# A change to a kernel

A Trainium2 kernel in raw Bass. Each change is traced through the code before it is run; then its result is given, and at the end why.

## The inputs

The reference program's inputs, by name, type and shape:

~~~text
x: float32 [8, 512, 512]
ctx_1024: float32 [8, 77, 512]
L0_ffn_w1: float32 [2048, 512]
L0_ffn_b1: float32 [2048]
L0_ffn_w2: float32 [512, 2048]
L0_ffn_b2: float32 [512]
~~~

## The kernel

This version passes the check below. Parts that the changes do not touch are left out, as marked.

~~~python
import concourse.bass as bass
from concourse import mybir
from concourse.alu_op_type import AluOpType as ALU
from contextlib import ExitStack
ACT = mybir.ActivationFunctionType
AX = mybir.AxisListType.X
F32 = mybir.dt.float32
BF16 = mybir.dt.bfloat16
P = 128
B, S, D = 8, 512, 512
T = 77
FF = 2048
Q = S // P
K = D // P
NF = FF // P
NT = B * Q
BIG = 1.0e30
EPS_LN = 1.0e-5
EPS_Q = 1.0e-8
MAGIC = 12582912.0
TWO23 = 8388608.0
C = P // B
CW = S // C + 1
SK = T + C - 1
RW = CW + 1
LAST = S - 1 - (C - 1) * CW
PAD = C * CW
DIAG = 40.0
OUT = 128.0
def constants(np):
    p = np.arange(P)
    c = RW - np.arange(RW, dtype=np.float32)
    step = np.eye(P) + np.where((p[:, None] // C == p[None, :] // C) & (p[:, None] == p[None, :] + 1), 1 / OUT, 0)
    first = np.where(p % C == 0, 0, BIG)
    begin = np.where(p % C == C - 1, RW - 1 - LAST, 0)
    return {
        "identity": np.eye(P, dtype=np.float32),
        "walk_step": step.astype(np.float32),
# ... lines 39 to 44 stand in the diff
            return stack.enter_context(nc.sbuf_tensor(name, shape, dt))
        def sem(name):
            return stack.enter_context(nc.semaphore(name))
        big = sb("big", [P, 4 * NF * S])
        xq_store = sb("xq_store", [P, NF * S])
        w1q_store = sb("w1q_store", [P, 2 * Q * S])
        w2q_store = sb("w2q_store", [P, 2 * Q * S])
        ctx_rows = sb("ctx_rows", [P, B, D])
        ybuf = sb("ybuf", [P, 4, 512])
        ident = sb("ident", [P, P])
        identb = sb("identb", [P, P], BF16)
# ... lines 56 to 71 stand in the diff
        aff = sb("aff", [P, 6, NF])
        qrow = sb("qrow", [1, 8])
        qsc = sb("qsc", [P, 2, 2])
        onesr = sb("onesr", [1, P])
        hmax = sb("hmax", [P, B * 4])
        x2_dram = nc.dram_tensor("x2_dram", (B, P, Q, D), F32, kind="Internal").ap()
        h_dram = nc.dram_tensor("h_dram", (4, P, NF * S), F32, kind="Internal").ap()
        cost_dram = nc.dram_tensor("cost_dram", (B, C * (SK + 1) * CW), F32, kind="Internal").ap()
        s2_dram = nc.dram_tensor("s2_dram", (K, P), F32, kind="Internal").ap()
        half = 2 * NF * S
        X = big[:, 0:half].rearrange("p (b q d) -> p b q d", b=B, q=Q)
        Y2T = big[:, half:2 * half].rearrange("p (b k s) -> p b k s", b=B, k=K)
        H = big[:, :].rearrange("p (n f s) -> p n f s", n=4, f=NF)
        o = half
        R = big[:, o:o + (SK + 2) * RW]
        o += (SK + 2) * RW
        M = big[:, o:o + SK * RW]
        o += SK * RW
        COST = big[:, o:o + SK * CW]
        o += SK * CW
        L = big[:, o:o + SK * RW]
        o += SK * RW
        F = big[:, o:o + SK * RW]
        o += SK * RW
        assert o <= 2 * half
        ctxT = F[:, 0:K * B * T].rearrange("p (k n) -> p k n", k=K)
        dist = [z[:, 0:4 * PAD].rearrange("p (n s) -> p n s", n=4) for z in (R, M)]
        bbw = R[:, 4 * PAD:4 * PAD + 2 * Q * T].rearrange("p (n q i) -> p n q i", n=2, q=Q)
        tail = big[:, 2 * half - 2048:2 * half]
        spans = [tail[0:T, 264 * n:264 * n + 264].bitcast(BF16) for n in range(2)]
        path = [tail[0:T, 528 + 528 * n:528 + 528 * n + PAD] for n in range(2)]
        RAW = xq_store[:, :].rearrange("p (n s) -> p n s", n=NF)
        XQ = xq_store[:, :].bitcast(BF16).rearrange("p (b k s) -> p b k s", b=B, k=K)
        HQ = xq_store[:, :].bitcast(BF16).rearrange("p (n f s) -> p n f s", n=2, f=NF)
        Y = w1q_store[:, :].rearrange("p (n q d) -> p n q d", n=2, q=Q)
        YT = w2q_store[:, :].rearrange("p (n k s) -> p n k s", n=2, k=K)
        W1 = w1q_store[:, :].bitcast(BF16).rearrange("p (k f) -> p k f", k=K)
        W2 = w2q_store[:, :].bitcast(BF16).rearrange("p (f d) -> p f d", f=NF)
        XB = w1q_store[:, :].rearrange("p (n q d) -> p n q d", n=2, q=Q)
        s2row = ctx_rows[:, 0, :]
        b2row = ctx_rows[:, 1, :]
        brow = [ctx_rows[:, 2 + n, :] for n in range(6)]
# ... lines 114 to 119 stand in the diff
        s_raw = [sem(f"s_raw{n}") for n in range(3)]
        s_zero = sem("s_zero")
        s_gz = sem("s_gz")
        s_gw = [sem(f"s_gw{n}") for n in range(2)]
        s_cost = sem("s_cost")
        s_tiny = sem("s_tiny")
        s_wmax = sem("s_wmax")
        s_ctp = sem("s_ctp")
        s_ctc = sem("s_ctc")
        s_var = sem("s_var")
        s_sd = sem("s_sd")
        s_y = sem("s_y")
        s_ytp = sem("s_ytp")
        s_ytc = sem("s_ytc")
        s_bb = sem("s_bb")
        s_d = sem("s_d")
        s_d2 = sem("s_d2")
        s_s0 = sem("s_s0")
        s_rc = sem("s_rc")
        s_c = sem("s_c")
        s_v = sem("s_v")
        s_wt = sem("s_wt")
        s_wq = sem("s_wq")
        s_wtp = sem("s_wtp")
        s_wtc = sem("s_wtc")
        s_dp = sem("s_dp")
# ... lines 146 to 151 left out
        s_ex = sem("s_ex")
        s_x2 = sem("s_x2")
        s_nb = sem("s_nb")
        s_y2 = sem("s_y2")
# ... lines 156 to 176 left out
        s_o = sem("s_o")
        s_sum = sem("s_sum")
        s_out = [sem(f"s_out{n}") for n in range(2)]
        s_s2w = sem("s_s2w")
        s_s2r = sem("s_s2r")
        s_b1 = sem("s_b1")
        s_rows = sem("s_rows")
        block = stack.enter_context(nc.Block())
        x_v = x.rearrange("b (q p) d -> b p q d", p=P)
        out_v = out.rearrange("b (q p) d -> b p q d", p=P)
        w1_v = w1.rearrange("(n p) d -> p n d", p=P)
        w2_v = w2.rearrange("(n p) (h f) -> p n h f", p=P, h=4)
# ... lines 189 to 205 stand in the diff
            sp.wait_ge(s_zero, 1)
            for b in range(B):
                sp.dma_start(cost_dram[b, 0:C * SK * CW].rearrange("(c t) -> c t", c=C),
                             COST[C * b:C * b + C, :]).then_inc(s_gz, 16)
            sp.dma_start(cost_dram[:, C * SK * CW:].rearrange("b (o n) -> (b o) n", o=1),
                         COST[0:B, 0:C * CW]).then_inc(s_gz, 16)
            sp.wait_ge(s_gz, 16 * (B + 1))
            for b in range(B):
                sp.wait_ge(s_c, b + 1)
                skewed = cost_dram[b].rearrange("(c z) -> c z", c=C)[:, 0:T * CW]
                sp.dma_start(skewed.rearrange("c (i j) -> i c j", j=CW),
                             dist[b % 2][0:T, 3, :].rearrange("i (c j) -> i c j", j=CW)).then_inc(s_gw[b % 2], 16)
            for n in range(2):
                sp.wait_ge(s_gw[n], 16 * B // 2)
            for b in range(B):
                sp.dma_start(COST[C * b:C * b + C, :],
                             cost_dram[b, 0:C * SK * CW].rearrange("(c t) -> c t", c=C)).then_inc(s_cost, 16)
            sp.wait_ge(s_wq, NF)
            sp.dma_start(RAW.rearrange("p (n h) s -> p n h s", n=4), w2_v).then_inc(s_raw[2], 16)
            for b in range(B):
                sp.wait_ge(s_x2, (b + 1) * Q)
                sp.dma_start(x2_dram[b], X[:, b, :, :]).then_inc(s_spill, 16)
            sp.wait_ge(s_s2w, 16)
            sp.wait_ge(s_ex, B * Q)
            sp.dma_start(s2row, s2_dram.rearrange("n (o p) -> o (n p)", o=1).broadcast_to([P, D])).then_inc(s_s2r, 16)
            sp.dma_start(brow[0], b2.rearrange("(o n) -> o n", o=1).broadcast_to([P, D])).then_inc(s_s2r, 16)
            for n in range(4):
                for g in range(4):
                    sp.wait_ge(s_h, n * NF + 4 * g + 4)
                    sp.dma_start(h_dram[n, :, g * 2048:g * 2048 + 2048],
                                 H[:, n, 4 * g:4 * g + 4, :]).then_inc(s_hsp[n], 16)
            for i in range(B):
                if i == 0:
                    sp.wait_ge(s_spill, 16 * B)
                    sp.wait_ge(s_l1, B * NF)
# ... lines 241 to 257 left out
        @block.gpsimd
        def _(pool):
            g = nc.gpsimd
            g.memset(COST, 0.0).then_inc(s_zero, 1)
            g.memset(tiny[:, :], 1e-30).then_inc(s_tiny, 1)
            g.memset(onesr[:, :], 1.0).then_inc(s_tiny, 1)
            g.memset(magic[:, :], MAGIC).then_inc(s_tiny, 1)
            for n in range(2):
                g.memset(dist[n][0:T, 3, S:PAD], BIG).then_inc(s_tiny, 1)
            pool.wait_ge(s_const, 64)
            g.tensor_copy(identb[:, :], ident[:, :]).then_inc(s_tiny, 1)
            g.tensor_copy(walk[:, :], ybuf[:, 0, 0:P]).then_inc(s_tiny, 1)
# ... lines 270 to 287 stand in the diff
                    pool.wait_ge(s_ex, Q * (b - 1))
                g.tensor_tensor(path[b % 2], spans[0], spans[1], ALU.mult).then_inc(s_path, 1)
            pool.wait_ge(s_rows, 1)
            for i in range(B):
                pool.wait_ge(s_xb[i % 2], 16 * (i // 2 + 1))
                for q in range(Q):
                    g.tensor_tensor(XB[:, i % 2, q, :], XB[:, i % 2, q, :], b2row, ALU.add).then_inc(s_xbb, 1)
                for q in range(Q):
                    n = i * Q + q
                    pool.wait_ge(s_xbb, n + 1)
                    pool.wait_ge(s_o, n + 1)
                    g.tensor_tensor(XB[:, i % 2, q, :], XB[:, i % 2, q, :], ybuf[:, q, :], ALU.add).then_inc(s_sum, 1)
        @block.scalar
        def _(act):
            a = nc.scalar
            ID = ACT.Identity
            for n in range(2 * K):
# ... lines 305 to 313 stand in the diff
                if b >= 2:
                    act.wait_ge(s_c, b - 1)
                a.activation(t[:, 0, 0:S], bank[4 + b % 2][0:T, :], ACT.Relu, bias=aa[0:T, b:b + 1],
# ... lines 317 to 342 stand in the diff
                m = n - 2
                if m >= 0:
                    act.wait_ge(s_wtp, m + 1)
                    src = bank[m % 2][:, 0:256].bitcast(BF16).rearrange("p (k f) -> p k f", k=4)
                    if m < NF:
                        dst = W1[:, :, m * P:m * P + P]
                    else:
                        dt_, h = (m - NF) // 4, (m - NF) % 4
                        dst = W2[:, 4 * h:4 * h + 4, dt_ * P:dt_ * P + P]
# ... lines 352 to 366 stand in the diff
            def tokens_up(b):
                a.activation(Y2T[:, b, :, :], Y2T[:, b, :, :], ID, bias=magic[:, :],
                             scale=qsc[:, 0, 1:2]).then_inc(s_xt, 1)
            act.wait_ge(s_qs, 1)
            act.wait_ge(s_y2c, B * K)
            for b in range(B):
                tokens_up(b)
            act.wait_ge(s_aff, 1)
            act.wait_ge(s_spill, 16 * B)
            for n in range(B):
                if n == 2:
                    act.wait_ge(s_xq, B)
                for f in range(NF):
                    if n >= 4 and f == 0:
                        act.wait_ge(s_hsp[n - 4], 64)
                    act.wait_ge(s_l1, n * NF + f + 1)
                    if n >= 4 and f % 4 == 0:
                        act.wait_ge(s_hm, (n - 4) * 4 + f // 4 + 1)
                    a.activation(H[:, n % 4, f, :], bank[f % 8][:, :], ACT.Relu, bias=aff[:, 1, f:f + 1],
                                 scale=aff[:, 0, f:f + 1]).then_inc(s_h, 1)
            act.wait_ge(s_qs, 2)
            for i in range(B):
                for g in range(4):
                    if i >= 4:
                        act.wait_ge(s_hre[i - 4], 64)
                    a.activation(H[:, i % 4, 4 * g:4 * g + 4, :], H[:, i % 4, 4 * g:4 * g + 4, :], ID,
                                 bias=magic[:, :], scale=qsc[:, 1, 1:2]).then_inc(s_ht, 1)
        @block.vector
        def _(dve):
            v = nc.vector
            chain = [0]
            def link(ins):
# ... lines 399 to 466 stand in the diff
            for n in range(2):
# ... lines 468 to 475 stand in the diff
            for t in range(SK):
# ... lines 477 to 514 stand in the diff
            link(v.tensor_scalar(wcodes[:, 1, :], wcodes[:, 0, :], DIAG + 0.5, -DIAG, ALU.is_ge, ALU.mult))
            link(v.tensor_tensor(wcodes[:, 2, :], wcodes[:, 0, :], wcodes[:, 1, :], ALU.add))
            link(v.tensor_scalar(wcodes[:, 1, :], walked[:, :], DIAG + 0.5, -DIAG - 1, ALU.is_ge, ALU.mult))
            v.tensor_tensor(wcodes[:, 3, :], walked[:, :], wcodes[:, 1, :], ALU.add).then_inc(s_dsk, 1)
            dve.wait_ge(s_dskp, 1)
            link(v.tensor_copy(span[0:T, :, :], bank[7][0:T, 0:2 * P].rearrange("p (n c) -> p n c", n=2)))
            def on_path(b):
                c3 = codes[0:T, 1:RW].unsqueeze(1).broadcast_to([T, C, CW])
                sp3 = span[0:T, :, :].rearrange("p n (c b) -> p n b c", b=B)
                if b >= 1:
                    dve.wait_ge(s_path, b)
                for n, op in ((0, ALU.is_ge), (1, ALU.is_le)):
                    ins = v.tensor_tensor(spans[n].rearrange("p (c j) -> p c j", c=C), c3,
# ... lines 528 to 550 stand in the diff
                link(v.tensor_reduce(qrow[:, 0:1], bank[7][0:1, 0:P], AX, ALU.max))
                link(v.tensor_scalar(qrow[:, 1:2], qrow[:, 0:1], EPS_Q, 1.0 / 255.0, ALU.max, ALU.mult))
                v.reciprocal(qrow[:, 2:3], qrow[:, 1:2]).then_inc(s_qr, 1)
                dve.wait_ge(s_qb, n + 1)
                v.tensor_copy(qsc[:, n, :], bank[6][:, 0:2]).then_inc(s_qs, 1)
                dve.wait_ge(s_qs, n + 1)
            def on_grid(dst, bias, scale, t):
                link(v.reciprocal(t[0], scale))
                link(v.tensor_tensor(t[0], bias, t[0], ALU.mult))
                link(v.scalar_tensor_tensor(out=t[1], in0=t[0], scalar=-1.0, in1=t[0], op0=ALU.mult, op1=ALU.max))
                link(v.tensor_scalar(t[2], t[1], TWO23, TWO23, ALU.add, ALU.subtract))
                link(v.tensor_tensor(t[3], t[1], t[2], ALU.subtract))
                link(v.scalar_tensor_tensor(out=t[3], in0=t[1], scalar=TWO23, in1=t[3], op0=ALU.is_ge, op1=ALU.mult))
                link(v.tensor_tensor(t[2], t[2], t[3], ALU.add))
                link(v.tensor_scalar(t[0], t[0], 0.0, 2.0, ALU.is_ge, ALU.mult))
                link(v.scalar_tensor_tensor(out=t[2], in0=t[0], scalar=-1.0, in1=t[2], op0=ALU.add, op1=ALU.mult))
                v.tensor_tensor(dst, t[2], scale, ALU.mult).then_inc(s_aff if dst is not b2row else s_rows, 1)
            step_size(0, ymax[:, 0:NT])
            def tokens_down(b):
                dve.wait_ge(s_xt, b + 1)
                v.tensor_scalar(XQ[:, b, :, :], Y2T[:, b, :, :], MAGIC, 0.0, ALU.subtract, ALU.max).then_inc(s_xq, 1)
            dve.wait_ge(s_wtp, 2 * NF)
            tokens_down(0)
            link(v.tensor_scalar(aff[:, 0, :], wsc[:, 1, 0:NF], qsc[:, 0, 0:1], None, ALU.mult))
# ... lines 575 to 578 left out
            for n in range(B * 4):
                dve.wait_ge(s_h, 4 * n + 4)
                tb, g = n // 4, n % 4
                v.tensor_reduce(hmax[:, n:n + 1], H[:, tb % 4, 4 * g:4 * g + 4, :].rearrange("p f s -> p (f s)"), AX,
# ... lines 583 to 586 left out
            def hidden(i):
                for g in range(4):
# ... lines 589 to 591 left out
                    v.tensor_scalar(HQ[:, i % 2, 4 * g:4 * g + 4, :], H[:, i % 4, 4 * g:4 * g + 4, :], MAGIC, 255.0,
                                    ALU.subtract, ALU.min).then_inc(s_hq, 1)
            hidden(0)
            link(v.tensor_scalar(s2row, s2row, qsc[:, 1, 0:1], None, ALU.mult))
            on_grid(b2row, brow[0], s2row, brow[1:5])
            for i in range(B):
                if i + 1 < B:
                    hidden(i + 1)
                for q in range(Q):
# ... lines 601 to 604 left out
                    v.tensor_tensor(ybuf[:, q, :], bank[n % 4][:, :], s2row, ALU.mult).then_inc(s_o, 1)
        @block.tensor
        def _(pe):
            t = nc.tensor
            pe.wait_ge(s_ctx, 16)
            pe.wait_ge(s_const, 64)
            for n in range(2 * K):
# ... lines 612 to 614 left out
                for j in range(4):
                    last = t.transpose(bank[n % 4][:, T * j:T * j + T],
                                       ctx_rows[0:T, 4 * h + j, k * P:k * P + P], ident[0:T, 0:T])
                last.then_inc(s_ctp, 1)
            def turn(b):
                for k in range(K):
                    if b == 0 and k == 0:
                        pe.wait_ge(s_ctc, 2 * K)
                    if b >= 1:
                        pe.wait_ge(s_ytc, (b - 1) * K + k + 1)
                    for q in range(Q):
                        if k == 0:
                            pe.wait_ge(s_y, b * Q + q + 1)
                        last = t.transpose(bank[k][:, q * P:q * P + P], Y[:, b % 2, q, k * P:k * P + P], ident[:, :])
                    last.then_inc(s_ytp, 1)
            def distances(b):
                d = bank[4 + b % 2][0:T, :]
# ... lines 632 to 638 stand in the diff
                    last = t.matmul(d[:, q * P:q * P + P], bbw[:, b % 2, q, :], ident[:, :], start=False,
                                    stop=(q == Q - 1))
                last.then_inc(s_d, 1)
            for b in range(B):
                turn(b)
# ... lines 644 to 663 stand in the diff
                    last = t.matmul(bank[7][0:T, n * P + c * B:n * P + c * B + B], wcodes[:, 2 + n, c:c + T],
                                    identb[:, c:c + C * (B - 1) + 1:C], start=True, stop=True)
            last.then_inc(s_dskp, 1)
            def gather(b):
                pe.wait_ge(s_path, b + 1)
                for q in range(Q):
                    n = b * Q + q
                    if n == 0:
                        pe.wait_ge(s_d2, B)
                    if n >= 2:
                        pe.wait_ge(s_x2, n - 1)
                    t.matmul(bank[4 + n % 4][:, :], path[b % 2][:, q * P:q * P + P], ctx_rows[0:T, b, :],
                             start=True, stop=True).then_inc(s_ex, 1)
            def turn2(b):
                for k in range(K):
                    if b == 0 and k == 0:
                        pe.wait_ge(s_wtc, 2 * NF)
                    if b >= 1:
                        pe.wait_ge(s_y2c, (b - 1) * K + k + 1)
                    for q in range(Q):
                        if k == 0:
                            pe.wait_ge(s_y2, b * Q + q + 1)
                        last = t.transpose(bank[k][:, q * P:q * P + P], ybuf[:, q, k * P:k * P + P], ident[:, :])
                    last.then_inc(s_y2p, 1)
# ... lines 688 to 692 left out
            def spread(n):
                pe.wait_ge(s_mx, n + 1)
                t.transpose(bank[7][0:1, 0:P], ymax[:, NT + n:NT + n + 1], ident[:, :]).then_inc(s_mxp, 1)
                pe.wait_ge(s_qr, n + 1)
                t.matmul(bank[6][:, 0:2], onesr[:, :], qrow[:, 1:3], start=True, stop=True).then_inc(s_qb, 1)
            pe.wait_ge(s_x2, B * Q)
            spread(0)
            pe.wait_ge(s_qs, 1)
            pe.wait_ge(s_y2c, B * K)
            for b in range(B):
                pe.wait_ge(s_xq, b + 1)
                for f in range(NF):
                    n = b * NF + f
                    if n >= 8:
                        pe.wait_ge(s_h, n - 7)
                    for k in range(K):
                        last = t.matmul(bank[f % 8][:, :], W1[:, k, f * P:f * P + P], XQ[:, b, k, :],
                                        start=(k == 0), stop=(k == K - 1))
                    last.then_inc(s_l1, 1)
            pe.wait_ge(s_h, B * NF)
            spread(1)
            for i in range(B):
                for q in range(Q):
# ... lines 716 to 718 left out
                    for f in range(NF):
                        if q == 0 and f % 4 == 0:
                            pe.wait_ge(s_hq, 4 * i + f // 4 + 1)
                        last = t.matmul(bank[n % 4][:, :], HQ[:, i % 2, f, q * P:q * P + P], W2[:, f, :],
                                        start=(f == 0), stop=(f == NF - 1))
                    last.then_inc(s_l2, 1)
_INS = ["x", "ctx_1024", "L0_ffn_w1", "L0_ffn_b1", "L0_ffn_w2", "L0_ffn_b2"]
def kernel(**inputs):
# ... lines 727 to 737 left out
    out = nc.dram_tensor("out_0", (B, S, D), F32, kind="ExternalOutput").ap()
# ... lines 739 to 741 left out
~~~

## The check

Each version is built for the chip and then run in the instruction-level simulator with its race detector on. The run must end, and the outputs must be finite and agree with the reference within bounds. A version can fail by a data race, a semaphore race, a deadlock, NaN or inf, wrong values, a read of memory that it has not written, or a refusal by the build. The simulator fills memory that was never written with NaN and refuses most reads of bytes that still belong to an earlier tile.

## Change 1, to the kernel above

~~~diff
--- before.py
+++ after.py
@@ -39,6 +39,9 @@
         "codes": np.broadcast_to(np.concatenate([c, c + DIAG]), (P, 2 * RW)).astype(np.float32).copy(),
         "ends": np.stack([first, begin], 1).astype(np.float32),
     }
+WB = 8
+RECIP_BITS = float(0x7EF311C3)
+I32 = mybir.dt.int32
 def build(nc, x, ctx_in, w1, b1, w2, b2, identity, walk_step, codes_in, ends_in, out):
     with ExitStack() as stack:
         def sb(name, shape, dt=F32):
@@ -56,16 +59,17 @@
         walk = sb("walk", [P, P], BF16)
         codes = sb("codes", [P, 2 * RW])
         ends = sb("ends", [P, 2])
-        stats = sb("stats", [P, Q, 6])
-        mv = sb("mv", [P, Q, 2])
-        small = sb("small", [P, 8, Q])
+        stats = sb("stats", [P, 2, Q, 6])
+        mv = sb("mv", [P, 2, Q, 2])
+        small = sb("small", [P, 2, 7, Q])
         aa = sb("aa", [P, B])
         tiny = sb("tiny", [P, 1])
         magic = sb("magic", [P, 1])
         walked = sb("walked", [P, SK], BF16)
         wcodes = sb("wcodes", [P, 4, SK], BF16)
         span = sb("span", [P, 2, P])
-        rmax = sb("rmax", [P, Q])
+        rmax = sb("rmax", [P, 2, Q])
+        part = sb("part", [P, 8])
         ymax = sb("ymax", [P, NT + 4])
         wsc = sb("wsc", [P, 3, 20])
         bcol = sb("bcol", [P, NF])
@@ -114,6 +118,13 @@
         wqb = ybuf[:, :, :].rearrange("p n s -> p (n s)").bitcast(BF16).rearrange("p (n s) -> p n s", n=8)
         bank = [stack.enter_context(nc.psum_tensor(f"bank{n}", [P, 512], F32)) for n in range(8)]
         s_dve = sem("s_dve")
+        s_way = sem("s_way")
+        s_w2m = sem("s_w2m")
+        s_small = sem("s_small")
+        s_stat = sem("s_stat")
+        s_aa = sem("s_aa")
+        s_sq = sem("s_sq")
+        s_e = sem("s_e")
         s_const = sem("s_const")
         s_ctx = sem("s_ctx")
         s_x = [sem(f"s_xin{b}") for b in range(B)]
@@ -189,17 +200,17 @@
         order = [4, 5, 6, 7, 0, 1, 2, 3]
         @block.sync
         def _(sp):
-            sp.dma_start(ctx_rows[0:T, :, :], ctx_in.rearrange("b i d -> i b d")).then_inc(s_ctx, 16)
+            sp.dma_start(X[:, 0, :, :], x_v[0]).then_inc(s_x[0], 16)
             for dst, src in ((ident[:, :], identity), (ybuf[:, 0, 0:P], walk_step), (codes[:, :], codes_in),
                              (ends[:, :], ends_in)):
                 sp.dma_start(dst, src).then_inc(s_const, 16)
-            sp.dma_start(X[:, 0, :, :], x_v[0]).then_inc(s_x[0], 16)
-            sp.dma_start(RAW.rearrange("p (n h) s -> p n h s", n=4), w2_v).then_inc(s_raw[0], 16)
-            for b in range(1, 4):
+            sp.dma_start(ctx_rows[0:T, :, :], ctx_in.rearrange("b i d -> i b d")).then_inc(s_ctx, 16)
+            for b in range(1, 3):
                 sp.dma_start(X[:, b, :, :], x_v[b]).then_inc(s_x[b], 16)
-            sp.wait_ge(s_wmax, 1)
-            sp.dma_start(RAW, w1_v).then_inc(s_raw[1], 16)
-            for b in range(4, B):
+            for n in range(2):
+                sp.dma_start(RAW[:, 8 * n:8 * n + 8, :], w1_v[:, 8 * n:8 * n + 8, :]).then_inc(s_raw[n], 16)
+                sp.dma_start(X[:, 3 + n, :, :], x_v[3 + n]).then_inc(s_x[3 + n], 16)
+            for b in range(5, B):
                 sp.dma_start(X[:, b, :, :], x_v[b]).then_inc(s_x[b], 16)
             with nc.allow_non_contiguous_dma(reason="2048 words, off the critical path"):
                 sp.dma_start(bcol[:, :], b1.rearrange("(n p) -> p n", p=P)).then_inc(s_b1, 16)
@@ -270,18 +281,17 @@
             pool.wait_ge(s_tiny, 7)
             for b in range(B):
                 t = dist[b % 2][0:T]
+                pool.wait_ge(s_sq, b + 1)
+                g.tensor_tensor(t[:, 2, 0:S], t[:, 0, 0:S], t[:, 2, 0:S], ALU.subtract).then_inc(s_v, 1)
+                pool.wait_ge(s_v, b + 1)
                 pool.wait_ge(s_rc, b + 1)
-                g.tensor_tensor(t[:, 2, 0:S], t[:, 0, 0:S], t[:, 2, 0:S], ALU.mult).then_inc(s_v, 1)
-                pool.wait_ge(s_v, b + 1)
-                if b >= 2:
-                    pool.wait_ge(s_gw[b % 2], 16 * (b // 2))
-                g.tensor_tensor(t[:, 3, 0:S], t[:, 1, 0:S], t[:, 2, 0:S], ALU.add).then_inc(s_c, 1)
+                g.tensor_tensor(t[:, 2, 0:S], t[:, 2, 0:S], t[:, 3, 0:S], ALU.mult).then_inc(s_e, 1)
             for n in range(2 * NF):
                 pool.wait_ge(s_wt, n + 1)
                 if n >= 8:
                     pool.wait_ge(s_wtp, n - 7)
-                g.tensor_scalar(wqb[:, n % 8, :], RAW[:, n % NF, :], MAGIC, 127.0, ALU.subtract,
-                                ALU.min).then_inc(s_wq, 1)
+                g.tensor_scalar(wqb[:, n % 8, :], RAW[:, n % NF, :], -MAGIC, 1.0, ALU.add,
+                                ALU.mult).then_inc(s_wq, 1)
             for b in range(B):
                 pool.wait_ge(s_ab, b + 1)
                 if b >= 2:
@@ -305,9 +315,9 @@
                 act.wait_ge(s_ctp, n + 1)
                 k, h = n // 2, n % 2
                 a.activation(ctxT[:, k, 4 * T * h:4 * T * h + 4 * T], bank[n % 4][:, 0:4 * T], ID).then_inc(s_ctc, 1)
-            def roots(b):
-                act.wait_ge(s_var, b + 1)
-                a.activation(small[:, 1, :], small[:, 0, :], ACT.Sqrt).then_inc(s_sd, 1)
+            def root(n, wait):
+                act.wait_ge(s_var, wait)
+                a.activation(small[:, n % 2, 1, :], small[:, n % 2, 0, :], ACT.Sqrt).then_inc(s_sd, 1)
             def costs(b):
                 t = dist[b % 2][0:T]
                 act.wait_ge(s_d, b + 1)
@@ -317,26 +327,34 @@
                              scale=-2.0).then_inc(s_d2, 1)
                 act.wait_ge(s_d2, b + 1)
                 a.activation(t[:, 1, 0:S], t[:, 0, 0:S], ACT.Sqrt, bias=tiny[0:T, :]).then_inc(s_s0, 1)
+                act.wait_ge(s_s0, b + 1)
+                a.activation(t[:, 2, 0:S], t[:, 1, 0:S], ACT.Square).then_inc(s_sq, 1)
             act.wait_ge(s_tiny, 7)
-            act.wait_ge(s_bb, B)
-            roots(0)
+            root(0, 1)
+            for b in range(B):
+                if b >= 2:
+                    act.wait_ge(s_aa, b - 1)
+                a.activation(ybuf[0:T, 1 + b % 2, :], ctx_rows[0:T, b, :], ACT.Square,
+                             accum_out=aa[0:T, b:b + 1]).then_inc(s_aa, 1)
+            act.wait_ge(s_aa, B)
+            root(1, 2)
             for b in range(B):
                 if b >= 2:
                     act.wait_ge(s_d, b - 1)
                 for k in range(K):
                     act.wait_ge(s_ytp, b * K + k + 1)
                     a.activation(YT[:, b % 2, k, :], bank[k][:, :], ID).then_inc(s_ytc, 1)
-                if b + 1 < B:
-                    roots(b + 1)
                 if b >= 1:
                     costs(b - 1)
+                if b + 2 < B:
+                    root(b, b + 3)
             costs(B - 1)
             for n in range(2 * NF + 2):
                 if n < 2 * NF:
                     if n == 0:
-                        act.wait_ge(s_wmax, 3)
-                    if n == NF:
-                        act.wait_ge(s_raw[2], 16)
+                        act.wait_ge(s_wmax, 1)
+                    if n >= NF and n % 4 == 0:
+                        act.wait_ge(s_wmax, 2 + (n - NF) // 4)
                     col = n if n < NF else NF + (n - NF) // 4
                     a.activation(RAW[:, n % NF, :], RAW[:, n % NF, :], ID, bias=magic[:, :],
                                  scale=wsc[:, 2, col:col + 1]).then_inc(s_wt, 1)
@@ -352,15 +370,16 @@
                     a.activation(dst, src, ID).then_inc(s_wtc, 1)
             with nc.allow_non_contiguous_dma(reason="512 words, off the critical path"):
                 act.dma_start(s2_dram.rearrange("n p -> p n"), wsc[:, 1, NF:NF + 4]).then_inc(s_s2w, 16)
-            for b in range(B):
-                act.wait_ge(s_var, B + b + 1)
-                a.activation(small[:, 1, :], small[:, 0, :], ACT.Sqrt).then_inc(s_sd, 1)
+            root(0, B + 1)
+            for b in range(B):
                 act.wait_ge(s_nb, b + 1)
                 if b >= 1:
                     act.wait_ge(s_y2p, K * b)
                 for q in range(Q):
-                    a.activation(ybuf[:, q, :], X[:, b, q, :], ID, bias=small[:, 6, q:q + 1],
-                                 scale=small[:, 5, q:q + 1]).then_inc(s_y2, 1)
+                    a.activation(ybuf[:, q, :], X[:, b, q, :], ID, bias=small[:, b % 2, 6, q:q + 1],
+                                 scale=small[:, b % 2, 5, q:q + 1]).then_inc(s_y2, 1)
+                if b + 1 < B:
+                    root(b + 1, B + b + 2)
                 for k in range(K):
                     act.wait_ge(s_y2p, b * K + k + 1)
                     a.activation(Y2T[:, b, k, :], bank[k][:, :], ID).then_inc(s_y2c, 1)
@@ -399,68 +418,91 @@
                 chain[0] += 1
                 ins.then_inc(s_dve, 1)
                 dve.wait_ge(s_dve, chain[0])
-            def scales(at, n):
-                link(v.tensor_scalar(wsc[:, 1, at:at + n], wsc[:, 0, at:at + n], EPS_Q, 1.0 / 127.0, ALU.max, ALU.mult))
-                v.reciprocal(wsc[:, 2, at:at + n], wsc[:, 1, at:at + n]).then_inc(s_wmax, 1)
-            def moments(b, src, last):
-                for q in range(Q):
-                    v.bn_stats(stats[:, q, :], src[:, q, :]).then_inc(s_dve, 1)
-                chain[0] += Q
-                dve.wait_ge(s_dve, chain[0])
-                for q in range(Q):
-                    v.bn_aggr(mv[:, q, :], stats[:, q, :]).then_inc(s_dve, 1)
-                chain[0] += Q
-                dve.wait_ge(s_dve, chain[0])
-                v.tensor_scalar(small[:, 0, :], mv[:, :, 1], EPS_LN, None, ALU.add).then_inc(s_var, 1)
-                dve.wait_ge(s_sd, last)
-                link(v.reciprocal(small[:, 2, :], small[:, 1, :]))
-                link(v.tensor_tensor(small[:, 3, :], small[:, 2, :], small[:, 2, :], ALU.mult))
-                link(v.tensor_tensor(small[:, 3, :], small[:, 3, :], small[:, 0, :], ALU.mult))
-                link(v.tensor_scalar(small[:, 3, :], small[:, 3, :], -0.5, 1.5, ALU.mult, ALU.add))
-            dve.wait_ge(s_ctx, 16)
-            for b in range(B):
-                if b >= 2:
-                    dve.wait_ge(s_bb, b - 1)
-                v.tensor_tensor_reduce(dist[0][0:T, b % 2, 0:S], ctx_rows[0:T, b, :], ctx_rows[0:T, b, :], 1.0, 0.0,
-                                       ALU.mult, ALU.add, aa[0:T, b:b + 1]).then_inc(s_bb, 1)
-            def weights_max(n):
-                dve.wait_ge(s_raw[n], 16)
+            smalls = [0]
+            def small_done(ins):
+                smalls[0] += 1
+                ins.then_inc(s_small, 1)
+            def after_small():
+                dve.wait_ge(s_small, smalls[0])
+            def one_bn(b, q, src, base):
+                v.bn_stats(stats[:, b % 2, q, :], src).then_inc(s_stat, 1)
+            def rsqrt_step(b, n):
+                m = small[:, b % 2]
+                after_small()
                 if n == 0:
-                    link(v.tensor_reduce(wsc[:, 0, NF:NF + 4], RAW.rearrange("p (n h) s -> p n (h s)", n=4), AX,
-                                         ALU.max, apply_absolute_value=True))
-                    scales(NF, 4)
+                    small_done(v.reciprocal(m[:, 2, :], m[:, 1, :]))
+                elif n == 1:
+                    small_done(v.tensor_tensor(m[:, 3, :], m[:, 2, :], m[:, 2, :], ALU.mult))
+                elif n == 2:
+                    small_done(v.tensor_tensor(m[:, 3, :], m[:, 3, :], m[:, 0, :], ALU.mult))
+                elif n == 3:
+                    small_done(v.tensor_scalar(m[:, 3, :], m[:, 3, :], -0.5, 1.5, ALU.mult, ALU.add))
                 else:
-                    link(v.tensor_reduce(wsc[:, 0, 0:NF], RAW, AX, ALU.max, apply_absolute_value=True))
-                    scales(0, NF)
-            def after_costs(b):
-                t = dist[b % 2][0:T]
-                dve.wait_ge(s_s0, b + 1)
-                v.reciprocal(t[:, 2, 0:S], t[:, 1, 0:S]).then_inc(s_rc, 1)
-            for b in range(B):
-                dve.wait_ge(s_x[b], 16)
-                moments(b, X[:, b, :, :], b + 1)
-                link(v.tensor_tensor(small[:, 5, :], small[:, 2, :], small[:, 3, :], ALU.mult))
-                link(v.tensor_tensor(small[:, 4, :], small[:, 5, :], small[:, 5, :], ALU.mult))
-                link(v.tensor_tensor(small[:, 4, :], small[:, 4, :], mv[:, :, 1], ALU.mult))
-                if b >= 2:
-                    dve.wait_ge(s_d, b - 1)
-                v.tensor_scalar(bbw[:, b % 2, :, :], small[:, 4, :].unsqueeze(2).broadcast_to([P, Q, T]), -0.5 * D,
-                                None, ALU.mult).then_inc(s_bb, 1)
-                if b >= 2:
-                    dve.wait_ge(s_ytp, K * (b - 1))
-                for q in range(Q):
-                    v.tensor_scalar(Y[:, b % 2, q, :], X[:, b, q, :], mv[:, q, 0:1], small[:, 5, q:q + 1],
-                                    ALU.subtract, ALU.mult).then_inc(s_y, 1)
-                dve.wait_ge(s_y, Q * (b + 1))
-                if b == 1:
-                    weights_max(0)
-                if b == 5:
-                    weights_max(1)
-                if b >= 2:
-                    after_costs(b - 2)
-            after_costs(B - 2)
-            after_costs(B - 1)
-            v.memset(wsc[:, 0, 0:1], 0.0).then_inc(s_wmax, 1)
+                    small_done(v.tensor_tensor(m[:, 5, :], m[:, 2, :], m[:, 3, :], ALU.mult))
+            def variance(b, n):
+                dve.wait_ge(s_stat, n)
+                for q in range(Q):
+                    v.bn_aggr(mv[:, b % 2, q, :], stats[:, b % 2, q, :]).then_inc(s_small, 1)
+                smalls[0] += Q
+                after_small()
+                v.tensor_scalar(small[:, b % 2, 0, :], mv[:, b % 2, :, 1], EPS_LN, None, ALU.add).then_inc(s_var, 1)
+            def w1_max(n):
+                if n % 8 == 0:
+                    dve.wait_ge(s_raw[n // 8], 16)
+                v.tensor_reduce(wsc[:, 0, n:n + 1], RAW[:, n, :], AX, ALU.max,
+                                apply_absolute_value=True).then_inc(s_dve, 1)
+                chain[0] += 1
+            for b in range(B + 4):
+                p = b - 1
+                if b < B:
+                    dve.wait_ge(s_x[b], 16)
+                for q in range(Q):
+                    if b < B:
+                        v.bn_stats(stats[:, b % 2, q, :], X[:, b, q, :]).then_inc(s_stat, 1)
+                    if 0 <= p < B:
+                        if q == 0:
+                            dve.wait_ge(s_sd, p + 1)
+                        rsqrt_step(p, q)
+                if 0 <= p < B:
+                    rsqrt_step(p, 4)
+                    m = small[:, p % 2]
+                    after_small()
+                    small_done(v.tensor_tensor(m[:, 4, :], m[:, 5, :], m[:, 5, :], ALU.mult))
+                if b < B:
+                    variance(b, Q * (b + 1))
+                if 0 <= p < B:
+                    if p >= 2:
+                        dve.wait_ge(s_ytp, K * (p - 1))
+                    for q in range(Q):
+                        v.tensor_scalar(Y[:, p % 2, q, :], X[:, p, q, :], mv[:, p % 2, q, 0:1], m[:, 5, q:q + 1],
+                                        ALU.subtract, ALU.mult).then_inc(s_y, 1)
+                    after_small()
+                    small_done(v.tensor_tensor(m[:, 4, :], m[:, 4, :], mv[:, p % 2, :, 1], ALU.mult))
+                if b - 3 >= 0 and b - 3 < B:
+                    n = b - 3
+                    t = dist[n % 2][0:T]
+                    dve.wait_ge(s_s0, n + 1)
+                    if n >= 2:
+                        dve.wait_ge(s_gw[n % 2], 16 * (n // 2))
+                    v.tensor_scalar(t[:, 3, 0:S].bitcast(I32), t[:, 1, 0:S].bitcast(I32), -1.0, RECIP_BITS, ALU.mult,
+                                    ALU.add).then_inc(s_rc, 1)
+                if 3 <= b < 11:
+                    w1_max(2 * (b - 3))
+                if 0 <= p < B:
+                    after_small()
+                    if p >= 2:
+                        dve.wait_ge(s_d, p - 1)
+                    v.tensor_scalar(bbw[:, p % 2, :, :], m[:, 4, :].unsqueeze(2).broadcast_to([P, Q, T]), -0.5 * D,
+                                    None, ALU.mult).then_inc(s_bb, 1)
+                if 3 <= b < 11:
+                    w1_max(2 * (b - 3) + 1)
+                if b - 3 >= 0 and b - 3 < B:
+                    dve.wait_ge(s_e, n + 1)
+                    v.scalar_tensor_tensor(out=t[:, 3, 0:S], in0=t[:, 1, 0:S], scalar=2.0, in1=t[:, 2, 0:S],
+                                           op0=ALU.mult, op1=ALU.add).then_inc(s_c, 1)
+            dve.wait_ge(s_dve, chain[0])
+            link(v.tensor_scalar(wsc[:, 1, 0:NF], wsc[:, 0, 0:NF], EPS_Q, 1.0 / 127.0, ALU.max, ALU.mult))
+            v.reciprocal(wsc[:, 2, 0:NF], wsc[:, 1, 0:NF]).then_inc(s_wmax, 1)
             def row(t, a, n):
                 return R[:, t * RW + a:t * RW + a + n]
             left = [C * (i // C) + (i % C - 1) % C for i in range(32)]
@@ -468,8 +510,11 @@
                 dve.wait_ge(s_gw[n], 16 * B // 2)
             link(v.memset(R[:, 0:2 * RW], BIG))
             link(v.tensor_copy(R[:, 0:1], ends[:, 0:1]))
-            v.memset(L, 0.0).then_inc(s_dve, 1)
-            v.memset(F, OUT).then_inc(s_dve, 1)
+            R3 = R.rearrange("p (t j) -> p t j", j=RW)
+            L3 = L.rearrange("p (t j) -> p t j", j=RW)
+            F3 = F.rearrange("p (t j) -> p t j", j=RW)
+            v.memset(L3[:, :, 0:1], 0.0).then_inc(s_dve, 1)
+            v.memset(F3[:, :, 0:1], OUT).then_inc(s_dve, 1)
             chain[0] += 2
             v.tensor_tensor(M[:, 0:CW], row(0, 1, CW), row(0, 0, CW), ALU.min).then_inc(s_dp, 1)
             dve.wait_ge(s_cost, 16 * B)
@@ -477,38 +522,74 @@
                 dve.wait_ge(s_dp, 1 + 3 * t)
                 v.tensor_tensor_scan(row(t + 1, 1, CW), M[:, t * CW:t * CW + CW], COST[:, t * CW:t * CW + CW],
                                      row(t + 1, 0, 1), ALU.min, ALU.add).then_inc(s_dp, 1)
+                v.tensor_tensor(F3[:, t, 1:RW], row(t, 0, CW), row(t, 1, CW), ALU.is_le).then_inc(s_dve, 1)
                 dve.wait_ge(s_dp, 2 + 3 * t)
                 if t + 1 < SK:
                     v.tensor_tensor(M[:, (t + 1) * CW:(t + 2) * CW], row(t + 1, 1, CW), row(t + 1, 0, CW),
                                     ALU.min).then_inc(s_dp, 1)
                     v.stream_shuffle(row(t + 2, 0, 1), row(t + 1, CW, 1), left).then_inc(s_dp, 1)
-            dve.wait_ge(s_dp, 2 + 3 * (SK - 1))
+                v.tensor_tensor(L3[:, t, 1:RW], row(t + 1, 0, CW), M[:, t * CW:t * CW + CW],
+                                ALU.is_lt).then_inc(s_dve, 1)
+            chain[0] += 2 * SK
             dve.wait_ge(s_dve, chain[0])
-            R3 = R.rearrange("p (t j) -> p t j", j=RW)
-            M3 = M[:, 0:SK * CW].rearrange("p (t j) -> p t j", j=CW)
-            L3 = L.rearrange("p (t j) -> p t j", j=RW)
-            F3 = F.rearrange("p (t j) -> p t j", j=RW)
-            v.tensor_tensor(L3[:, :, 1:RW], R3[:, 1:SK + 1, 0:CW], M3, ALU.is_lt).then_inc(s_dve, 1)
-            v.tensor_tensor(F3[:, :, 1:RW], R3[:, 0:SK, 0:CW], R3[:, 0:SK, 1:RW], ALU.is_le).then_inc(s_dve, 1)
-            chain[0] += 2
-            dve.wait_ge(s_dve, chain[0])
-            link(v.scalar_tensor_tensor(out=F3[:, :, 1:RW], in0=F3[:, :, 1:RW], scalar=DIAG + 1,
-                                        in1=codes[:, 1:RW].unsqueeze(1).broadcast_to([P, SK, CW]),
-                                        op0=ALU.mult, op1=ALU.add))
-            link(v.scalar_tensor_tensor(out=F3[:, :, 1:RW], in0=L3[:, :, 1:RW], scalar=0.0, in1=F3[:, :, 1:RW],
-                                        op0=ALU.is_equal, op1=ALU.mult))
-            link(v.tensor_tensor_scan(M, L, F, OUT, ALU.mult, ALU.add))
             N3 = M.rearrange("p (t j) -> p t j", j=RW)
+            def way_on(k, n):
+                e = SK - k * WB
+                a = max(e - WB, 0)
+                if e <= 0:
+                    return
+                if n == 0:
+                    v.scalar_tensor_tensor(out=F3[:, a:e, 1:RW], in0=F3[:, a:e, 1:RW], scalar=DIAG + 1,
+                                           in1=codes[:, 1:RW].unsqueeze(1).broadcast_to([P, e - a, CW]),
+                                           op0=ALU.mult, op1=ALU.add).then_inc(s_way, 1)
+                elif n == 1:
+                    dve.wait_ge(s_way, 3 * k + 1)
+                    v.scalar_tensor_tensor(out=F3[:, a:e, 1:RW], in0=L3[:, a:e, 1:RW], scalar=0.0,
+                                           in1=F3[:, a:e, 1:RW], op0=ALU.is_equal, op1=ALU.mult).then_inc(s_way, 1)
+                else:
+                    dve.wait_ge(s_way, 3 * k + 2)
+                    v.tensor_tensor_scan(M[:, a * RW:e * RW], L[:, a * RW:e * RW], F[:, a * RW:e * RW], OUT,
+                                         ALU.mult, ALU.add).then_inc(s_way, 1)
+            def w2_max(j):
+                n, i = j // 11, j % 11
+                if n >= K:
+                    return
+                col = wsc[:, :, NF + n:NF + n + 1]
+                if j == 0:
+                    dve.wait_ge(s_raw[2], 16)
+                if i < 8:
+                    if i == 0 and n:
+                        dve.wait_ge(s_w2m, 10 * n)
+                    v.tensor_reduce(part[:, i:i + 1], RAW[:, 4 * n + i // 2, 256 * (i % 2):256 * (i % 2) + 256], AX,
+                                    ALU.max, apply_absolute_value=True).then_inc(s_w2m, 1)
+                elif i == 8:
+                    dve.wait_ge(s_w2m, 10 * n + 8)
+                    v.tensor_reduce(col[:, 0, :], part[:, :], AX, ALU.max).then_inc(s_w2m, 1)
+                elif i == 9:
+                    dve.wait_ge(s_w2m, 10 * n + 9)
+                    v.tensor_scalar(col[:, 1, :], col[:, 0, :], EPS_Q, 1.0 / 127.0, ALU.max,
+                                    ALU.mult).then_inc(s_w2m, 1)
+                else:
+                    dve.wait_ge(s_w2m, 10 * n + 10)
+                    v.reciprocal(col[:, 2, :], col[:, 1, :]).then_inc(s_wmax, 1)
+            for n in range(3):
+                way_on(0, n)
             both = codes[:, :].rearrange("p (n j) -> p n j", n=2)
-            junk = F[:, 0:2 * RW].rearrange("p (n j) -> p n j", n=2)
+            junk = COST[:, 0:2 * RW].rearrange("p (n j) -> p n j", n=2)
             for n in range(SK):
                 t = SK - 1 - n
                 if n:
                     dve.wait_ge(s_step, n)
+                if n % WB == 0:
+                    dve.wait_ge(s_way, 3 * (n // WB) + 3)
                 at = ends[:, 1:2] if n == 0 else bank[6][:, t:t + 1]
                 v.scalar_tensor_tensor(out=junk, in0=both, scalar=at,
                                        in1=N3[:, t, :].unsqueeze(1).broadcast_to([P, 2, RW]), op0=ALU.is_equal,
                                        op1=ALU.mult, accum_out=walked[:, t:t + 1]).then_inc(s_look, 1)
+                if n % WB < 3:
+                    way_on(n // WB + 1, n % WB)
+                else:
+                    w2_max((WB - 3) * (n // WB) + n % WB - 3)
             dve.wait_ge(s_look, SK)
             link(v.tensor_copy(wcodes[:, 0, SK - 1:SK], ends[:, 1:2]))
             link(v.tensor_copy(wcodes[:, 0, 0:SK - 1], bank[6][:, 0:SK - 1]))
@@ -528,23 +609,41 @@
                                           sp3[:, n, b, :].unsqueeze(2).broadcast_to([T, C, CW]), op)
                 ins.then_inc(s_ab, 1)
             on_path(0)
-            for b in range(B):
-                if b + 1 < B:
-                    on_path(b + 1)
+            on_path(1)
+            for b in range(B + 1):
+                p = b - 1
+                m = small[:, p % 2]
+                if b >= 2:
+                    dve.wait_ge(s_y2, Q * (b - 1))
                 for q in range(Q):
                     n = b * Q + q
-                    dve.wait_ge(s_ex, n + 1)
-                    v.tensor_tensor_reduce(X[:, b, q, :], bank[4 + n % 4][:, :], X[:, b, q, :], 1.0, -3.0e38, ALU.add,
-                                           ALU.max, rmax[:, q:q + 1]).then_inc(s_x2, 1)
-                dve.wait_ge(s_x2, Q * (b + 1))
-                if b >= 1:
-                    dve.wait_ge(s_y2, Q * b)
-                moments(b, X[:, b, :, :], B + b + 1)
-                link(v.tensor_tensor(small[:, 5, :], small[:, 2, :], small[:, 3, :], ALU.mult))
-                v.scalar_tensor_tensor(out=small[:, 6, :], in0=mv[:, :, 0], scalar=-1.0, in1=small[:, 5, :],
-                                       op0=ALU.mult, op1=ALU.mult).then_inc(s_nb, 1)
-                link(v.tensor_tensor(small[:, 4, :], rmax[:, :], mv[:, :, 0], ALU.subtract))
-                link(v.tensor_tensor(ymax[:, b * Q:b * Q + Q], small[:, 4, :], small[:, 5, :], ALU.mult))
+                    if b < B:
+                        dve.wait_ge(s_ex, n + 1)
+                        v.tensor_tensor_reduce(X[:, b, q, :], bank[4 + n % 4][:, :], X[:, b, q, :], 1.0, -3.0e38,
+                                               ALU.add, ALU.max, rmax[:, b % 2, q:q + 1]).then_inc(s_x2, 1)
+                    if p >= 0:
+                        if q == 0:
+                            dve.wait_ge(s_sd, B + p + 1)
+                        rsqrt_step(p, q)
+                for q in range(Q):
+                    if b < B:
+                        dve.wait_ge(s_x2, b * Q + q + 1)
+                        v.bn_stats(stats[:, b % 2, q, :], X[:, b, q, :]).then_inc(s_stat, 1)
+                    if p >= 0 and q == 0:
+                        rsqrt_step(p, 4)
+                    elif p >= 0 and q == 1:
+                        after_small()
+                        v.scalar_tensor_tensor(out=m[:, 6, :], in0=mv[:, p % 2, :, 0], scalar=-1.0, in1=m[:, 5, :],
+                                               op0=ALU.mult, op1=ALU.mult).then_inc(s_nb, 1)
+                        small_done(v.tensor_tensor(m[:, 4, :], rmax[:, p % 2, :], mv[:, p % 2, :, 0], ALU.subtract))
+                    elif p >= 0 and q == 2:
+                        after_small()
+                        small_done(v.tensor_tensor(ymax[:, p * Q:p * Q + Q], m[:, 4, :], m[:, 5, :], ALU.mult))
+                if b < B:
+                    variance(b, Q * (B + b + 1))
+                if b + 2 < B:
+                    on_path(b + 2)
+            after_small()
             def step_size(n, src):
                 v.tensor_reduce(ymax[:, NT + n:NT + n + 1], src, AX, ALU.max).then_inc(s_mx, 1)
                 dve.wait_ge(s_mxp, n + 1)
@@ -632,7 +731,7 @@
                 pe.wait_ge(s_ytc, (b + 1) * K)
                 if b >= 2:
                     pe.wait_ge(s_d2, b - 1)
-                pe.wait_ge(s_bb, B + b + 1)
+                pe.wait_ge(s_bb, b + 1)
                 for k in range(K):
                     t.matmul(d, ctxT[:, k, b * T:b * T + T], YT[:, b % 2, k, :], start=(k == 0), stop=False)
                 for q in range(Q):
@@ -644,20 +743,27 @@
                 if b >= 1:
                     distances(b - 1)
             distances(B - 1)
-            for n in range(2 * NF):
-                pe.wait_ge(s_wq, n + 1)
-                if n == 0:
-                    pe.wait_ge(s_ytc, B * K)
-                if n >= 2:
-                    pe.wait_ge(s_wtc, n - 1)
-                dst = bank[n % 2][:, 0:256].bitcast(BF16)
+            def turn_weights(n, k):
+                if k == 0:
+                    pe.wait_ge(s_wq, n + 1)
+                    if n == 0:
+                        pe.wait_ge(s_ytc, B * K)
+                    if n >= 2:
+                        pe.wait_ge(s_wtc, n - 1)
+                ins = t.transpose(bank[n % 2][:, 64 * k:64 * k + 64].bitcast(BF16), wqb[:, n % 8, k * P:k * P + P],
+                                  identb[:, :])
+                if k == 3:
+                    ins.then_inc(s_wtp, 1)
+            for n in range(NF):
                 for k in range(4):
-                    last = t.transpose(dst[:, k * P:k * P + P], wqb[:, n % 8, k * P:k * P + P], identb[:, :])
-                last.then_inc(s_wtp, 1)
+                    turn_weights(n, k)
             for n in range(SK - 1):
                 c = SK - 1 - n
                 pe.wait_ge(s_look, n + 1)
                 t.matmul(bank[6][:, c - 1:c], walk[:, :], walked[:, c:c + 1], start=True, stop=True).then_inc(s_step, 1)
+                for j in range(2 * (n - 27), 2 * (n - 27) + 2):
+                    if 0 <= j < 4 * NF:
+                        turn_weights(NF + j // 4, j % 4)
             pe.wait_ge(s_dsk, 1)
             for n in range(2):
                 for c in range(C):
~~~

### Trace

1. Hunks in order.
- Constants `WB`, `RECIP_BITS`, `I32`.
- `stats`, `mv`, `small`, `rmax` gain a parity slot; `part` [P, 8] is new.
- Semaphores `s_way`, `s_w2m`, `s_small`, `s_stat`, `s_aa`, `s_sq`, `s_e` are added.
- Sync: x, ctx and w1 loads reordered; w1 comes in two halves on `s_raw[0]` and `s_raw[1]`; the early w2 load goes.
- Pool: cost becomes a residual `t2 = t0 - t2`, then a product with `t3`; weight clamp removed.
- Scalar: `root`, `Square` into `ybuf`/`aa`, `s_sq`, new `s_wmax` waits, layer-norm roots moved.
- Vector: interleaved statistics, approximate reciprocal in `t3`, `w1_max`, F and L masks inside the table loop, `way_on` chunks, `w2_max` between walk steps, `junk` moved to COST, second layer norm pipelined.
- PE: `s_bb` count, weight transposes 16..31 interleaved with the walk.

2. Growth per partition is small: `stats` 96 B, `mv` 32 B, `small` 96 B, `rmax` 16 B, `part` 32 B. No space sum is needed.

3. Loads. RAW gets w1 in two halves, each with its own semaphore at 16; `w1_max` waits `s_raw[n // 8]` at n = 0 and 8. The w2 load follows `sp.wait_ge(s_wq, NF)`, after Pool has consumed all 16 w1 rows. ACT's `Square` reads `ctx_rows` after its `s_ctp` waits, and PE waited for `s_ctx` before those transposes. This closes.

4. Cost chain. For b, ACT writes t0, t1 and t2 (`s_sq`), Pool writes t2 (`s_v`), Vector writes t3 (`s_rc`), Pool multiplies (`s_e`), Vector writes t3 (`s_c`). Can slot reuse at b = 2 collide? ACT waits `s_c` >= 1 before t0, and Vector waits `s_gw[n % 2]` >= 16 before t3. The value is 2·s0 + (d − s0²)·r, with r near 1/s0: twice the refined root, a uniform scale that keeps every comparison. The fp32 arithmetic on integer bits rounds only low bits of an approximate reciprocal, used on a small residual. This closes.

5. First loop, can it block? At Vector b = 3, `s_sd` >= 3 needs `root(2)`, issued at the end of ACT's iteration 0 after `s_var` >= 3, which `variance(2)` gives in Vector's iteration 2. Then `s_s0` >= 1 needs `costs(0)` in ACT iteration 1, needing Y of batch 1 (Vector iteration 2), and `distances(0)`, needing `s_bb` >= 1 (iteration 1). At b = 10 the last costs need only batch 7, finished at iteration 8. This loop ends.

6. Table loop. `s_dp` is 1 plus 3 per row. At t = 0, F3 reads row 0, made before the loop; at t = 50 it follows the wait for 151, which covers the scan of t = 49 and the shuffle of t = 48. L3 follows the wait for 2 + 3t, so the scan that wrote row t+1 is done. At t = 91 no further M row is made. Column 0 of L and F is set by the memsets, the other columns by the loop. `chain[0] += 2 * SK` matches its increments.

7. `way_on`. SK = 77 + 16 − 1 = 92. Chunk 0 covers rows 84..91; chunk 11 covers 0..3. Column 0 of L is 0 and of F is OUT, so the scan restarts on each row and the chunks agree with one whole scan. Chunk k+1 is issued at walk positions 0, 1, 2 of block k, and `s_way` 3(k+1)+3 is reached before the next block. The last wait is 36, and 12 chunks give 36. This closes. `junk` is 68 columns of COST, which the table loop has finished with.

8. When does each W2 scale appear? The only `s_wmax` increments printed are one for w1 and `v.reciprocal(col[:, 2, :], col[:, 1, :]).then_inc(s_wmax, 1)` at i = 10, that is j = 10, 21, 32, 43. The walk issues `w2_max((WB - 3) * (n // WB) + n % WB - 3)`, only when n % 8 >= 3.
- j = 10: n = 19, count 2.
- j = 21: 5·4 + 1, so n = 36, count 3.
- j = 32: 5·6 + 2, so n = 53, count 4.
- j = 43: 5·8 + 3, so n = 70, count 5.

9. When does ACT need them? `if n >= NF and n % 4 == 0: act.wait_ge(s_wmax, 2 + (n - NF) // 4)`: weights 16, 20, 24, 28 need 2, 3, 4, 5. Blocking at n = 16 leaves row blocks 14 and 15 unevacuated, but PE's `turn_weights(15)` needs only `s_wtc` >= 14, met by ACT's passes 2..15. So PE enters the walk.

10. When does PE need the quantised rows? `for j in range(2 * (n - 27), 2 * (n - 27) + 2)` with `turn_weights(NF + j // 4, j % 4)`: two transposes a step, a row block every two steps.
- Weight 16 at PE step 27: scale count 2 came at Vector step 19.
- Weight 20 at PE step 35 (j = 16): needs `s_wq` >= 21, hence `s_wmax` >= 3 from Vector step 36. The walk matmul of PE step 35 is issued before `turn_weights`, so `s_step` reaches 36, Vector step 36 runs its `w2_max(21)` and the count rises. It passes without one step to spare.
- Weight 24 at PE step 43 (j = 32): needs `s_wq` >= 25.

11. Follow weight 24. PE step 43 issues its matmul, `s_step` = 44, and then PE waits for `s_wq` >= 25. Pool's n = 24 waits for `s_wt` >= 25; ACT's n = 24 waits for `s_wmax` >= 4, which Vector issues only at step 53. Vector runs step 44 (`s_step` >= 44) and its `w2_max` call, then at step 45 waits for `s_step` >= 45. That increment belongs to PE step 44's matmul, which stands behind the blocked wait in PE's stream. The Trainium skill's architecture page says each engine has its own instruction stream and program counter and synchronizes through semaphores; nothing lets PE step past this wait.

12. Could Vector have more scales done by then? By step 44 it has issued j = 0..26: 5·5 + 4 − 3 = 26. Group 2 needs j = 22..32, so its reciprocal is not issued. Could `s_wmax` come from elsewhere? The old `scales` increments and the memset increment are removed, and no other printed line raises it; the omitted ranges are otherwise declarations or later phases. The cycle is PE → Pool → ACT → Vector → PE.

13. Remaining places. `part` reuse waits `s_w2m` >= 10·n, matching 8 + 1 + 1 increments per group. The second layer norm issues `variance(b)` before the next iteration needs its root, and alternating slots keep batch p apart from batch b. No earlier certain stop appears there. The transposes use `bank[n % 2]`, apart from the walk's `bank[6]`.

14. Weighing. The cycle of step 11 follows from fixed issue orders and counts, not from timing, so it holds on every schedule. The unusual bitcast arithmetic is a lesser doubt about acceptance. The forecast is a hang in the walk, with Vector at step 45, PE at `turn_weights(24, 0)`, Pool on `s_wt` and ACT on `s_wmax` >= 4.

Verdict before the run: it deadlocks (chance of passing: 3 in 100).

### Result

The version deadlocked.

~~~text
DeadlockException: Deadlock detected!
simulate(): machine quiescent with 23 timeline(s) still parked — deadlock:
  core 0 I-108: parked on SemWait { wait: SyncWait { sync_type: semaphore, id: 154, ant_name: Some("s_x2"), wait_mode: sem_ge_imm, wait_value: Some(4), wait_reg: None }, receive_overhead_ns: 0 }
  core 0 I-2427: parked on SemWait { wait: SyncWait { sync_type: semaphore, id: 148, ant_name: Some("s_step"), wait_mode: sem_ge_imm, wait_value: Some(45), wait_reg: None }, receive_overhead_ns: 7 }
  core 0 I-346: parked on SemWait { wait: SyncWait { sync_type: semaphore, id: 142, ant_name: Some("s_wt"), wait_mode: sem_ge_imm, wait_value: Some(25), wait_reg: None }, receive_overhead_ns: 8 }
  core 0 I-3788: parked on SemWait { wait: SyncWait { sync_type: semaphore, id: 143, ant_name: Some("s_wq"), wait_mode: sem_ge_imm, wait_value: Some(25), wait_reg: None }, receive_overhead_ns: 12 }
  core 0 I-774: parked on SemWait { wait: SyncWait { sync_type: semaphore, id: 127, ant_name: Some("s_wmax"), wait_mode: sem_ge_imm, wait_value: Some(4), wait_reg: None }, receive_overhead_ns: 8 }
[cut]
~~~

## Trying a fix

Steps 10 and 11 found this. PE waits for `s_wq` 25, Pool for `s_wt` 25, ACT for `s_wmax` 4 and Vector for `s_step` 45. Two transposes a step outrun the scales; one a step starts the groups at 27, 43, 59, 75 and still fits all 64.

~~~diff
--- before.py
+++ after.py
@@ -762,5 +762,5 @@
                 pe.wait_ge(s_look, n + 1)
                 t.matmul(bank[6][:, c - 1:c], walk[:, :], walked[:, c:c + 1], start=True, stop=True).then_inc(s_step, 1)
-                for j in range(2 * (n - 27), 2 * (n - 27) + 2):
+                for j in range(n - 27, n - 26):
                     if 0 <= j < 4 * NF:
                         turn_weights(NF + j // 4, j % 4)
~~~

A group that starts at PE step n needs its scale by Vector step n + 1. The scales come at 19, 36, 53 and 70, against limits of 28, 44, 60 and 76, which also cures the later group at weight 28. The range over 91 walk steps ends with j = 63 at n = 90, so no transpose is lost. The risk left is a fault in the second layer norm or in the approximated costs that the stop hid. Chance of passing: 85 in 100.

The patched version passed the check.

The run confirms the cure: the check passes with one transpose a step. It adds no wait; it only moves transposes to later walk steps in PE's stream. It gives up the pairs: each row block now takes four walk steps, and j = 63 falls on the last step, n = 90. Keeping two a step from step 45 would also meet the counts, with groups at 45, 53, 61 and 69, but was not run. The patched version was not run on a chip.

## Why change 1 failed

The deciding rule is in the code's own waits: PE's stream is in order, so each scale must come from a Vector step that PE's already issued matmuls allow. The architecture page describes these separate streams. Before the change, `weights_max` made all scales ahead of the walk, and all weight transposes stood before it. A chip would hang too, since the debugging page lists unsatisfiable semaphore waits as a cause of hangs (not run).

The trace in hindsight. The decisive step is 11, on the counts of steps 8 to 10; step 12 rules out any other source of `s_wmax`. The message bears out step 10 as well, in that weight 20 passes. The doubt in step 14 about the "unusual bitcast arithmetic" is settled for the check, since the patched version keeps those lines. One clause of step 12 is too wide: it calls the left-out ranges "otherwise declarations or later phases", but lines 612 to 614 stand in PE's first loop, before the walk. Its conclusion holds, since the count of 4 never arrived. The trace named no second fault, and the run of the patched version showed none.

To carry over. When work that depends on scales made step by step in one engine is interleaved into a loop that hands off to that engine each step, tabulate the step at which each scale is made against the step at which it is needed, for every group; here the first two groups fit and the third closed a cycle.
